# A change to a kernel

A Trainium2 kernel in raw Bass. Each change is traced through the code before it is run; then its result is given, and at the end why.

## The inputs

From the reference program:

~~~python
kernel_name = 'mk_perceiver_d2_seqx_r8_276f8c'
~~~

The reference program's inputs, by name, type and shape:

~~~text
x: float32 [8, 64, 512]
ctx_4096: float32 [8, 1601, 512]
L0_xattn_Wq: float32 [512, 4096]
L0_xattn_bq: float32 [4096]
L0_xattn_Wkv: float32 [512, 2048]
L0_xattn_bkv: float32 [2048]
L0_xattn_Wo: float32 [4096, 512]
L0_xattn_bo: float32 [512]
L0_attn_W_in: float32 [2048, 512]
L0_attn_conv_w: float32 [1024, 4]
L0_attn_conv_b: float32 [1024]
L0_attn_W_x: float32 [64, 1024]
L0_attn_W_dt: float32 [1024, 32]
L0_attn_b_dt: float32 [1024]
L0_attn_A_log: float32 [1024, 16]
L0_attn_D: float32 [1024]
L0_attn_W_out: float32 [512, 1024]
L0_ffn_weight: float32 [512, 512]
L0_ffn_bias: float32 [512]
L1_attn_wq: float32 [512, 512]
L1_attn_wk: float32 [512, 512]
L1_attn_wv: float32 [512, 512]
L1_attn_wo: float32 [512, 512]
L1_ffn_w_gate: float32 [8, 170, 64]
L1_ffn_w_up: float32 [8, 170, 64]
L1_ffn_w_down: float32 [8, 64, 170]
~~~

## The kernel

This version passes the check below. Parts that the changes do not touch are left out, as marked.

~~~python
from contextlib import ExitStack
import numpy as np
import concourse.bass as bass
from concourse import mybir
from concourse.alu_op_type import AluOpType as ALU
F32 = mybir.dt.float32
F32R = mybir.dt.float32r
ACT = mybir.ActivationFunctionType
AX_X = mybir.AxisListType.X
AX_XY = mybir.AxisListType.XY
P = 128
class Scope:
# ... lines 13 to 22 left out
    def sb(self, name, shape, dt=F32):
        return self.stack.enter_context(self.nc.sbuf_tensor(f"{self.name}_{name}", shape, dt))
    def ps(self, name, shape):
        return self.stack.enter_context(self.nc.psum_tensor(f"{self.name}_{name}", shape, F32))
    def sem(self, name):
        self.sems.append(self.nc.alloc_semaphore(f"{self.name}_{name}"))
        return self.sems[-1]
# ... lines 30 to 33 left out
def product(nc, out, left, right, first, last):
    nc.tensor.matmul(out, left[0], right[0], start=first, stop=False)
    nc.tensor.matmul(out, left[0], right[1], start=False, stop=False)
    return nc.tensor.matmul(out, left[1], right[0], start=False, stop=last)
# ... lines 38 to 41 left out
class Context:
    def __init__(self, nc, scope, ctx_t):
        self.nc, self.ctx_t = nc, ctx_t
        _, _, KC, self.S = ctx_t.shape
# ... lines 46 to 59 left out
    def split_first(self, pool):
        for part in (self.hi, self.lo):
            self.nc.gpsimd.memset(part[:, :, self.S:self.SE].bitcast(F32), 0.0).then_inc(self.pad_set, 1)
        pool.wait_ge(self.pad_set, 2)
        for t in range(len(self.TILES)):
# ... lines 65 to 68 left out
            self.nc.gpsimd.tensor_tensor(lo, src, hi.bitcast(F32), ALU.subtract).then_inc(self.lo_set, 1)
class EarlyWeights:
    def __init__(self, nc, scope, wk, wv):
        self.nc, self.wk, self.wv = nc, wk, wv
        _, _, KC, D = wk.shape
# ... lines 74 to 95 left out
class OutputInputs:
    def __init__(self, scope, context, early, o_dram, wo):
        B, _, _, GL = o_dram.shape
        G, H = wo.shape[2:]
# ... lines 100 to 109 left out
def cross_attention(nc, context, early, following, wk, wv, bk, bv, ident, ones, q_dram, o_dram):
    B, _, KC, S = context.ctx_t.shape
    NKV = wk.shape[0]
    D = wk.shape[3]
# ... lines 114 to 116 left out
    NC = -(-S // P)
# ... lines 118 to 142 left out
    with Scope(nc, "xa") as sc:
# ... lines 144 to 149 left out
        v_hi, v_lo = sc.sb("v_hi", [P, NC, 2 * D], F32R), sc.sb("v_lo", [P, NC, 2 * D], F32R)
# ... lines 151 to 242 left out
        def _(pool):
# ... lines 244 to 261 left out
            def split_ctx(b, n):
                for t, (c, w) in enumerate(TILES):
# ... lines 264 to 270 left out
                    nc.gpsimd.tensor_tensor(lo, raw, hi.bitcast(F32), ALU.subtract).then_inc(ctx_lo_set, 1)
            def low(b, j, start=0):
                for p in range(start, NP):
                    pool.wait_ge(hi_set, unit(b, j) * NP + p + 1)
                    nc.gpsimd.tensor_tensor(by_chunk(pt_lo, p), scored(j, p).rearrange("p g q c -> p g c q"),
                                            by_chunk(pt_hi, p).bitcast(F32), ALU.subtract).then_inc(lo_set, 1)
            def sum_low(b, j):
                pool.wait_ge(sum_hi_set, unit(b, j) + 1)
                nc.gpsimd.tensor_tensor(sum_lo[:, :], sums[:, 1, :], sum_hi[:, :].bitcast(F32),
                                        ALU.subtract).then_inc(sum_lo_set, 1)
# ... lines 281 to 403 left out
        def _(act):
# ... lines 405 to 410 left out
            def value_tile(b, j, g):
# ... lines 412 to 415 left out
                nc.scalar.activation(v_hi[0:r, 2 * g:2 * g + m, :],
                                     kv_ps[0:r, n % 2, 0:m * 2 * D].rearrange("p (c d) -> p c d", c=m),
                                     ACT.Copy).then_inc(kv_hi, 1)
            def copies(b, j, start, until):
                for g in range(start, until):
# ... lines 421 to 423 left out
                    nc.scalar.activation(st[0:r, j % 2, g, :, 0:m].rearrange("p q c -> p c q"),
                                         s_ps[0:r, g % NSLOT, 0:m * NQ].rearrange("p (c q) -> p c q", c=m),
                                         ACT.Copy).then_inc(s_free, 1)
# ... lines 427 to 435 left out
            def high(b, j, p):
                act.wait_ge(exp_set, unit(b, j) * NP + p + 1)
                act.wait_ge(o_full, unit(b, j) + 1)
                nc.scalar.activation(by_chunk(pt_hi, p), scored(j, p).rearrange("p g q c -> p g c q"),
                                     ACT.Copy).then_inc(hi_set, 1)
            def sum_high(b, j):
# ... lines 442 to 445 left out
                nc.scalar.activation(sum_hi[:, :], sums[:, 1, :], ACT.Copy).then_inc(sum_hi_set, 1)
# ... lines 447 to 509 left out
        def _(dve):
            def key_tile(b, j, t):
# ... lines 512 to 514 left out
                nc.vector.scalar_tensor_tensor(
                    out=k_lo[:, c:c + w], in0=kv_ps[:, n % 2, 0:w], scalar=bk_sb[:, j % NKV:j % NKV + 1],
                    in1=k_hi[:, c:c + w].bitcast(F32), op0=ALU.add, op1=ALU.subtract).then_inc(kv_free, 1)
            def value_tile(b, j, g):
# ... lines 519 to 522 left out
                nc.vector.tensor_tensor(v_lo[0:r, 2 * g:2 * g + m, :],
                                        kv_ps[0:r, n % 2, 0:m * 2 * D].rearrange("p (c d) -> p c d", c=m),
                                        v_hi[0:r, 2 * g:2 * g + m, :].bitcast(F32),
                                        ALU.subtract).then_inc(kv_free, 1)
# ... lines 527 to 572 left out
            def low(b, j, p):
                dve.wait_ge(hi_set, unit(b, j) * NP + p + 1)
                nc.vector.tensor_tensor(by_chunk(pt_lo, p), scored(j, p).rearrange("p g q c -> p g c q"),
                                        by_chunk(pt_hi, p).bitcast(F32), ALU.subtract).then_inc(lo_dve, 1)
# ... lines 577 to 640 left out
    def __init__(self, eng, sem, start=0):
        self.eng, self.sem, self.count = eng, sem, start
# ... lines 643 to 646 left out
def layernorm_transposed(nc, name, x_sb, xt_hi, xt_lo, ident, load=None, prepare=None, eps=1e-5, batches=None):
    _, RT, H = x_sb.shape
    KC = H // P
    with Scope(nc, name) as sc:
# ... lines 651 to 678 left out
        def _(dve):
            step = Chain(dve, own)
            nc.vector.memset(eps_sb[:, :], eps).then_inc(eps_set, 1)
            def inverse(r):
# ... lines 683 to 685 left out
                nc.vector.tensor_scalar(xn[:, r, :], x_sb[:, r, :], mv[:, r, 0:1], rstd[:, r:r + 1],
                                        ALU.subtract, ALU.mult).then_inc(xn_set, 1)
# ... lines 688 to 697 left out
        def _(act):
# ... lines 699 to 703 left out
            for r in range(RT):
                act.wait_ge(t_full, r + 1)
                nc.scalar.activation(rows(xt_hi, r), bank(r), ACT.Copy).then_inc(hi_set, 1)
# ... lines 707 to 713 left out
class RowNorm:
    def __init__(self, nc, scope, x_sb, xt_hi, xt_lo, ident, t_ps, eps=1e-5):
        self.nc, self.x_sb, self.xt_hi, self.xt_lo, self.ident, self.t_ps, self.eps = (
            nc, x_sb, xt_hi, xt_lo, ident, t_ps, eps)
        _, RT, H = x_sb.shape
        self.RT, self.KC = RT, H // P
# ... lines 720 to 737 left out
    def scaled(self, dve, r):
# ... lines 739 to 741 left out
        self.nc.vector.tensor_scalar(self.xn[:, r, :], self.x_sb[:, r, :], self.mv[:, r, 0:1], self.rstd[:, r:r + 1],
                                     ALU.subtract, ALU.mult).then_inc(self.xn_set, 1)
# ... lines 744 to 754 left out
    def high(self, act, r):
        act.wait_ge(self.turned, r + 1)
        self.nc.scalar.activation(self.rows(self.xt_hi, r), self.bank(r), ACT.Copy).then_inc(self.xt_hi_set, 1)
# ... lines 758 to 767 left out
def queries(nc, x_sb, ident, xt_hi, xt_lo, wq, bq, q_dram, context, early):
    NKV, _, KC, GD = wq.shape
    D = P
    G = GD // D
    B = q_dram.shape[0]
    R = xt_hi.shape[2]
    with Scope(nc, "q") as sc:
# ... lines 775 to 820 left out
        def _(act):
# ... lines 822 to 824 left out
            def weights(j0, i):
                act.wait_ge(w_in[i], (j0 + 2) * 8)
                act.wait_ge(q_full, (j0 + i + 1) * G)
                nc.scalar.activation(w_hi[:, i], raw[:, i], ACT.Copy).then_inc(w_hi_set, 1)
# ... lines 829 to 836 left out
        def _(dve):
            def low(n, i):
                dve.wait_ge(w_hi_set, n + 1)
                nc.vector.tensor_tensor(w_lo[:, i], raw[:, i], w_hi[:, i].bitcast(F32),
                                        ALU.subtract).then_inc(w_lo_set, 1)
# ... lines 842 to 860 left out
def attention_output(nc, x_sb, early, o_dram, wo, bo):
    B, NKV, D, GL = o_dram.shape
    G, H = wo.shape[2:]
    L = GL // G
    RT = B * L // P
    with Scope(nc, "wo") as sc:
# ... lines 867 to 883 left out
        def _(sp):
            sp.dma_start(bo_sb[:, :], bo.rearrange("(a n) -> a n", a=1).broadcast_to([P, H])).then_inc(bias_in, 16)
# ... lines 886 to 896 left out
        def _(act):
            with act.Fori(0, NKV // 2) as h:
                j0 = 2 * h
                for i in range(2):
                    act.wait_ge(a_in[i], (h + 1) * IN[i])
                    act.wait_ge(used, j0 + i + 1)
                    for g in range(G):
                        nc.scalar.activation(heads(o_hi, i)[:, g], spread(i)[:, g], ACT.Copy)
                        nc.scalar.activation(w_hi[:, i, g], weight(i, g), ACT.Copy).then_inc(hi_set, 1)
        @block.vector
        def _(dve):
            dve.sem_inc(lo_set, 2 * G)
            with dve.Fori(0, NKV // 2) as h:
                j0 = 2 * h
                for i in range(2):
                    for g in range(G):
# ... lines 913 to 915 left out
                        nc.vector.tensor_tensor(w_lo[:, i, g], weight(i, g), w_hi[:, i, g].bitcast(F32),
                                                ALU.subtract).then_inc(lo_set, 1)
# ... lines 918 to 925 left out
        def _(pe):
            pe.sem_inc(used, 2)
            def pair(j0, first, last):
                for i in range(2):
                    for g in range(G):
                        pe.wait_ge(lo_set, (j0 + i + 2) * G + g + 1)
                        for r in range(RT):
                            rs = slice(r * P, (r + 1) * P)
# ... lines 934 to 945 left out
def mamba_project(nc, x_sb, ident, xt_hi, xt_lo, w_in, conv_w, conv_b, w_x, u_sb, gate_sb, ssm_sb, B):
    DC, _, _, KC, _ = w_in.shape
    K = conv_w.shape[2]
    N = w_x.shape[2]
    R = xt_hi.shape[2]
    RT = R // P
    L = R // B
    with Scope(nc, "mp") as sc:
# ... lines 954 to 990 left out
        def _(pe):
            def ssm(c):
# ... lines 993 to 995 left out
                for r in range(RT):
                    rs = slice(r * P, (r + 1) * P)
# ... lines 998 to 1000 left out
            for c in range(DC):
                pe.wait_ge(w_lo_set, c + 1)
                for part in range(2):
                    if c >= 2:
                        pe.wait_ge((x_read, gate_read)[part], c - 1)
# ... lines 1006 to 1015 left out
        def _(act):
            def weights(c):
# ... lines 1018 to 1020 left out
                nc.scalar.activation(w_hi[:, c % 2], raw[:, c % 2], ACT.Copy).then_inc(w_hi_set, 1)
            def silu(c):
# ... lines 1023 to 1028 left out
                nc.scalar.activation(u_hi[:, c % 2], u_sb[:, c, :], ACT.Copy).then_inc(u_hi_set, 1)
            act.wait_ge(pad_set, 1)
            for c in range(DC):
# ... lines 1032 to 1036 left out
                nc.scalar.activation(xpad[:, c % 2, :, K - 1:], xg_ps[:, 2 * (c % 2), :].rearrange("p (b l) -> p b l", b=B),
                                     ACT.Copy).then_inc(x_read, 1)
# ... lines 1039 to 1044 left out
        def _(dve):
            step = Chain(dve, conv)
            def u_low(c):
                dve.wait_ge(u_hi_set, c + 1)
                nc.vector.tensor_tensor(u_lo[:, c % 2], u_sb[:, c, :], u_hi[:, c % 2].bitcast(F32),
                                        ALU.subtract).then_inc(u_lo_set, 1)
            dve.wait_ge(small_in, 48)
            for c in range(DC + 1):
                if 0 < c < DC:
                    dve.wait_ge(w_hi_set, c + 1)
                    nc.vector.tensor_tensor(w_lo[:, c % 2], raw[:, c % 2], w_hi[:, c % 2].bitcast(F32),
                                            ALU.subtract).then_inc(w_lo_set, 1)
# ... lines 1057 to 1084 left out
def mamba_parameters(nc, ssm_sb, u_sb, w_dt, b_dt, a_log, d_skip, ident, b_all, b_diag, c_all, dt_sb, dtu, a_sb, dk, work,
                     bc_dram, b_in, c_in, eps=1e-6):
    _, RT, N = ssm_sb.shape
    NS, DC, R = c_all.shape[1], dt_sb.shape[1], dt_sb.shape[2]
    RANK = N - 2 * NS
    HN = NS // len(b_in)
    with Scope(nc, "mr") as sc:
# ... lines 1092 to 1110 left out
        def _(sp):
# ... lines 1112 to 1119 left out
            for h in range(NS // HN):
                for at, (t, sem) in enumerate(((b_all, b_in), (c_all, c_in))):
# ... lines 1122 to 1128 left out
        def _(pool):
# ... lines 1130 to 1132 left out
            nc.gpsimd.tensor_tensor(wd_lo[:, :], wd_raw[0:RANK, :], wd_hi[0:RANK, :].bitcast(F32),
                                    ALU.subtract).then_inc(wd_set, 1)
# ... lines 1135 to 1146 left out
        def _(dve):
# ... lines 1148 to 1155 left out
            for i, (a, n) in enumerate(segments):
                for to in ((0, RANK) if i == 0 else (RANK + a,)):
                    nc.vector.tensor_tensor(nrm[:, :, to:to + n], ssm_sb[:, :, a:a + n],
                                            ms[:, :, i:i + 1].broadcast_to([P, RT, n]), ALU.mult).then_inc(nrm_set, 1)
# ... lines 1160 to 1162 left out
            nc.vector.tensor_tensor(n_both[RANK:2 * RANK, :], t_ps[RANK:2 * RANK, :], n_both[RANK:2 * RANK, :].bitcast(F32),
                                    ALU.subtract).then_inc(n_lo_set, 1)
# ... lines 1165 to 1189 left out
        def _(act):
# ... lines 1191 to 1193 left out
            nc.scalar.activation(n_both[:, :], t_ps[0:2 * RANK, :], ACT.Copy).then_inc(n_hi_set, 1)
# ... lines 1195 to 1206 left out
def mamba_scan(nc, u_sb, gate_sb, b_all, b_diag, c_all, b_in, c_in, dt_sb, dtu, a_sb, dk, d_bu, h_c, w_out, wo_raw, ident):
    DC, R = dt_sb.shape[1:]
    NS = c_all.shape[1]
    RT = b_diag.shape[2]
    DB, HN, B, L = d_bu.shape[1:]
    NH = NS // HN
# ... lines 1213 to 1228 left out
    with Scope(nc, "ms") as sc:
# ... lines 1230 to 1233 left out
        next_in, zero_set, dtu_set, da_set, dbu_set, dbu_full, h_set, hc_dve, hc_pool, y_full, y_out, y_set = (
            sc.sem(n) for n in ("next_in", "zero_set", "dtu_set", "da_set", "dbu_set", "dbu_full", "h_set",
# ... lines 1236 to 1255 left out
        def _(act):
# ... lines 1257 to 1271 left out
            def keep_turned(c):
# ... lines 1273 to 1275 left out
                nc.scalar.activation(dtu_t[:, c % 2], y_ps[:, c % 2, :].rearrange("p (r d) -> p r d", r=RT),
                                     ACT.Copy).then_inc(dtu_t_set, 1)
            act.wait_ge(zero_set, 1)
# ... lines 1279 to 1288 left out
        def _(pool):
# ... lines 1290 to 1303 left out
            nc.gpsimd.memset(zero[:, :, :, :], 0.0).then_inc(zero_set, 1)
# ... lines 1305 to 1403 left out
def mamba_output(nc, x_sb, y_sb, raw, following):
    DC, R = y_sb.shape[1:]
    H = raw.shape[2]
    RT = R // P
    with Scope(nc, "mo") as sc:
# ... lines 1409 to 1418 left out
        def _(act):
            for c in range(DC):
                nc.scalar.activation(y_hi[:, c, :], y_sb[:, c, :], ACT.Copy).then_inc(hi_set, 1)
                nc.scalar.activation(w_hi[:, c, :], raw[:, c, :], ACT.Copy).then_inc(hi_set, 1)
        @block.vector
        def _(dve):
            for c in range(DC):
                dve.wait_ge(hi_set, 2 * c + 2)
                nc.vector.tensor_tensor(y_lo[:, c, :], y_sb[:, c, :], y_hi[:, c, :].bitcast(F32), ALU.subtract)
                nc.vector.tensor_tensor(w_lo[:, c, :], raw[:, c, :], w_hi[:, c, :].bitcast(F32),
                                        ALU.subtract).then_inc(lo_set, 1)
# ... lines 1430 to 1434 left out
        def _(pe):
            for c in range(DC):
                pe.wait_ge(lo_set, c + 1)
                for r in range(RT):
                    rs = slice(r * P, (r + 1) * P)
# ... lines 1440 to 1443 left out
def mamba(nc, x_sb, ident, B, w_in, conv_w, conv_b, w_x, w_dt, b_dt, a_log, d_skip, w_out,
          following):
    RT = x_sb.shape[1]
    H = x_sb.shape[2]
    R = RT * P
    DC = w_in.shape[0]
    NS = a_log.shape[2]
    with Scope(nc, "mamba") as sc:
        u_sb, gate_sb = sc.sb("u", [P, DC, R]), sc.sb("gate", [P, DC, R])
        wo_raw = sc.sb("wo_raw", [P, DC, H])
        with Scope(nc, "mamba_a") as sc1:
            ssm_sb = sc1.sb("ssm", [P, RT, w_x.shape[2]])
            with Scope(nc, "mamba_x") as sc2:
                xt_hi, xt_lo = sc2.sb("xt_hi", [P, H // P, R], F32R), sc2.sb("xt_lo", [P, H // P, R], F32R)
# ... lines 1458 to 1474 left out
class TernaryWeights:
    def __init__(self, nc, scope, w, bias):
        self.nc, self.w, self.bias = nc, w, bias
        KC, H = w.shape[1:]
        self.tern_r = scope.sb("tern_r", [P, KC, H], F32R)
        self.tot, self.scale = scope.sb("tot", [P, 2]), scope.sb("scale", [P, 1])
        self.part, self.few = scope.sb("part", [P, 2]), scope.sb("few", [P, 1])
# ... lines 1482 to 1487 left out
    def make(self, dve):
        nc, raw, neg, tern, part = self.nc, self.raw, self.neg, self.tern, self.part
# ... lines 1490 to 1500 left out
    def totals(self, pe, bank, ones):
        pe.wait_ge(self.part_set, 1)
        self.nc.tensor.matmul(bank[:, 0:2], ones[:, :], self.part[:, :], start=True, stop=True).then_inc(self.tot_full, 1)
# ... lines 1504 to 1512 left out
def ternary_linear(nc, x_sb, xt_hi, xt_lo, weights, ones):
    KC, H = weights.w.shape[1:]
    R = xt_hi.shape[2]
    RT = R // P
    with Scope(nc, "tl") as sc:
# ... lines 1518 to 1538 left out
        def _(pe):
            weights.totals(pe, tot_ps, ones)
            for r in range(RT):
                rs = slice(r * P, (r + 1) * P)
# ... lines 1543 to 1547 left out
def context_attention(nc, x_sb, xt, ctx, ident):
    B, S, H = ctx.shape
    KC, L = xt.shape[1], xt.shape[4]
    BR = P // L
    SE = S + S % 2
    NC = -(-S // P)
# ... lines 1554 to 1569 left out
        for part in range(len(PARTS)):
# ... lines 1571 to 1581 left out
    with Scope(nc, "ca") as sc:
# ... lines 1583 to 1637 left out
        def _(pool):
            def low(b, g):
# ... lines 1640 to 1642 left out
                nc.gpsimd.tensor_tensor(n_lo[0:r, a:z, :], nat[0:r, b % 2, a:z, :],
                                        n_hi[0:r, a:z, :].bitcast(F32), ALU.subtract).then_inc(lo_set, 1)
# ... lines 1645 to 1652 left out
        def _(pe):
# ... lines 1654 to 1663 left out
            def score_part(b, t, part):
                c, w = TILES[t]
                if part == 0:
# ... lines 1667 to 1669 left out
                for k in range(KC)[PARTS[part]]:
# ... lines 1671 to 1679 left out
                if part == len(PARTS) - 1:
# ... lines 1681 to 1703 left out
            def step(b, has1, has2):
# ... lines 1705 to 1707 left out
                if has1:
                    for kind, at, part in SCORES:
                        if kind == "s":
                            score_part(b + 1, at, part)
# ... lines 1712 to 1746 left out
        def _(act):
            def high(b, c):
                r = rows(c)
                act.wait_ge(t_full, b * NC + c + 1)
                nc.scalar.activation(t_hi[:, :, c * P:c * P + r], transposed(c, r), ACT.Copy).then_inc(t_hi_set, 1)
            def natural(b, g):
                hi, src = natural_high(act, b, g)
                nc.scalar.activation(hi, src, ACT.Copy).then_inc(hi_act, 1)
            def step(b, has1, has2):
# ... lines 1756 to 1758 left out
                if has1:
                    for kind, at, part in SCORES:
# ... lines 1761 to 1776 left out
                if has1:
                    for g, a, z, r, last in pt_parts():
                        act.wait_ge(pt_full, (b + 1) * NB + g + 1)
                        nc.scalar.activation(pt[0:r, a:z, 0, :], bank(g, a, z, r), ACT.Copy).then_inc(pt_hi_set, 1)
# ... lines 1781 to 1785 left out
        def _(dve):
            parts = list(pt_parts())
            def low(b, c):
                r = rows(c)
                dve.wait_ge(t_hi_set, b * NC + c + 1)
                nc.vector.tensor_tensor(t_lo[:, :, c * P:c * P + r], transposed(c, r),
                                        t_hi[:, :, c * P:c * P + r].bitcast(F32), ALU.subtract).then_inc(t_free, 1)
            def natural_low(b, g):
# ... lines 1794 to 1798 left out
                nc.vector.tensor_tensor(n_lo[0:r, a:z, :], nat[0:r, b % 2, a:z, :],
                                        n_hi[0:r, a:z, :].bitcast(F32), ALU.subtract).then_inc(lo_last, 1)
# ... lines 1801 to 1808 left out
            def inverse(b):
                p, _ = place(b)
                dve.wait_ge(exp_set, b + 1)
                nc.vector.reciprocal(rden[p, b % BR:b % BR + 1], den[:, :]).then_inc(rden_set, 1)
            def residual(b):
# ... lines 1814 to 1816 left out
                for part in range(2):
                    if part:
                        dve.wait_ge(x_part, b + 1)
                    end = nc.vector.scalar_tensor_tensor(
                        out=x_sb[p, r, :], in0=c_ps[part * L:(part + 1) * L, :], scalar=rden[p, b % BR:b % BR + 1],
                        in1=x_sb[p, r, :], op0=ALU.mult, op1=ALU.add)
                    end.then_inc(c_free if part else x_part, 1)
            def step(b, has1, has2):
# ... lines 1825 to 1828 left out
                if has1:
                    for kind, at, part in SCORES:
                        if kind == "t":
                            low(n, at)
                        elif part == len(PARTS) - 1:
# ... lines 1834 to 1847 left out
                if has1:
                    for at, (g, a, z, r, last) in enumerate(parts):
                        dve.wait_ge(pt_hi_set, n * len(parts) + at + (1 if last else 2))
                        ins = nc.vector.tensor_tensor(pt[0:r, a:z, 1, :], bank(g, a, z, r),
                                                      pt[0:r, a:z, 0, :].bitcast(F32), ALU.subtract)
# ... lines 1853 to 1861 left out
class OctonionWeights:
    def __init__(self, nc, scope, given):
# ... lines 1864 to 1867 left out
        KC = given["sign_in"].shape[1]
        self.O, self.D8, self.KC, self.MAIN = O, D8, KC, given["w_down"].shape[0]
# ... lines 1870 to 1878 left out
        self.part, self.tot = scope.sb("part", [P, 4]), scope.sb("tot", [P, 4])
        self.scale, self.half, self.nhalf = (scope.sb(n, [P, 3]) for n in ("scale", "half", "nhalf"))
        self.w_in = [scope.sem(f"w_in{i}") for i in range(4)]
        self.sign_in_set, self.zero_set, self.part_set, self.tot_full, self.own, self.own_up, \
            self.own_down, self.up_tern, self.gate_tern, self.late_set, self.left_set, self.down_tern, self.down_set = (
            scope.sem(n) for n in ("sign_in_set", "zero_set", "part_set", "tot_full", "own", "own_up",
# ... lines 1885 to 1898 left out
    def zero(self, eng):
        eng.memset(self.rest[:, :, :, :], 0.0).then_inc(self.zero_set, 1)
    def load(self, sp):
# ... lines 1902 to 1908 left out
        sp.wait_ge(self.zero_set, 1)
# ... lines 1910 to 1912 left out
    def magnitude(self, act, spare, i):
# ... lines 1914 to 1920 left out
        self.nc.scalar.activation(spare[:, 0:w.shape[1]], w, ACT.Abs,
                                  accum_out=self.part[:, i:i + 1]).then_inc(self.part_set, 1)
    def totals(self, pe, bank, ones):
        pe.wait_ge(self.part_set, 4)
        self.nc.tensor.matmul(bank[:, 0:4], ones[:, :], self.part[:, :], start=True, stop=True).then_inc(self.tot_full, 1)
# ... lines 1926 to 1938 left out
    def ternary(self, step, w, spare, at):
        w = w.rearrange("p k o -> p (k o)")
        step(self.nc.vector.scalar_tensor_tensor(out=w, in0=w, scalar=self.half[:, at:at + 1], in1=spare[:, 0:w.shape[1]],
                                                 op0=ALU.is_gt, op1=ALU.subtract))
    def permuted(self, eng, out, src, sign, mask):
        n = out.shape[2]
        if mask == 0:
            return eng.tensor_tensor(out, src, sign.unsqueeze(2).broadcast_to([out.shape[0], 8, n]), ALU.mult)
# ... lines 1947 to 1949 left out
        for v in range(8):
# ... lines 1951 to 1953 left out
            to = (slice(None), *(x if b else slice(None) for x, b in zip(v, bits)))
            frm = (slice(None), *(1 - x if b else slice(None) for x, b in zip(v, bits)))
            sg = g[to]
            end = eng.tensor_tensor(o[to], s[frm], sg.unsqueeze(len(sg.shape)).broadcast_to([*sg.shape, n]), ALU.mult)
# ... lines 1958 to 1967 left out
    def spread_block(self, i, c):
        for kc in range(self.KC):
            end = self.nc.scalar.activation(self.main(i)[:, kc, c], self.raw[i][:, c ^ (2 * kc), 0:self.MAIN], ACT.Copy,
# ... lines 1971 to 1979 left out
def self_attention(nc, x_sb, xt_hi, xt_lo, w_qkv, w_o, rotary, head_mask, causal, ident, ones, B, NH, weights):
    RT, H = x_sb.shape[1:]
    KC = H // P
    R = RT * P
    L = R // B
    BR = P // L
    HD = H // NH
    HC = P // HD
    HP = P // L
    SCALE = float(HD) ** -0.5
    with Scope(nc, "sa") as top:
        qz_hi, qz_lo = (t[:, 0:RT * KC * BR * P].rearrange("p (r k b c) -> p r k b c", r=RT, k=KC, b=BR)
                        for t in weights.tern)
        kt_hi, kt_lo = (top.sb(n, [P, RT, KC, P], F32R) for n in ("kt_hi", "kt_lo"))
        v_hi, v_lo = (top.sb(n, [P, B, H], F32R) for n in ("v_hi", "v_lo"))
        hm, cm = top.sb("hm", [P, HC]), top.sb("cm", [P, L])
        with Scope(nc, "sa1") as sc:
            raw = sc.sb("raw", [P, 2, KC, H])
            w_hi, w_lo = sc.sb("w_hi", [P, 3, KC, H], F32R), sc.sb("w_lo", [P, 3, KC, H], F32R)
            rot = sc.sb("rot", [P, 3])
            w_in = [sc.sem(f"w_in{i}") for i in range(3)]
# ... lines 2001 to 2007 stand in the diff
                sp.dma_start(rot[:, :], rotary).then_inc(small_in, 16)
                sp.dma_start(hm[:, :], head_mask).then_inc(small_in, 16)
                sp.dma_start(cm[:, :], causal).then_inc(small_in, 16)
            def prepare(pool):
# ... lines 2012 to 2018 stand in the diff
            v_ps = sc.ps("v_ps", [P, 2, 512])
# ... lines 2020 to 2027 stand in the diff
                sp.dma_start(raw[:, 0], w_qkv[2]).then_inc(w_in[2], 16)
            @block.gpsimd
            def _(pool):
                nc.gpsimd.memset(qz_hi[:, :, :, :, :].bitcast(F32), 0.0).then_inc(zero_set, 1)
# ... lines 2032 to 2044 stand in the diff
                    pe.wait_ge(r_set, 2 * n + 2)
                    if n >= 2:
                        pe.wait_ge(t_free, n - 1)
                    for k in range(KC):
                        end = nc.tensor.transpose(t_ps[:, n % 2, k * P:(k + 1) * P], r_sb[:, n % 2, k * P:(k + 1) * P],
                                                  ident[:, :])
                    end.then_inc(t_full, 1)
                for n, (i, r) in enumerate(units):
                    pe.wait_ge(w_lo_set, i + 1)
                    if n >= 2:
                        pe.wait_ge(r_set, 2 * n - 2)
                    for k in range(KC):
                        rs = slice(r * P, (r + 1) * P)
                        end = product(nc, p_ps[:, n % 2, :], (xt_hi[:, k, rs], xt_lo[:, k, rs]),
                                      (w_hi[:, i, k, :], w_lo[:, i, k, :]), k == 0, k == KC - 1)
                    end.then_inc(p_full, 1)
                    if n > 0:
# ... lines 2062 to 2074 stand in the diff
                i, r = units[n]
                if i:
                    return [(kt_hi[:, r], kt_lo[:, r], bank.rearrange("p (k c) -> p k c", k=KC))]
                v = bank.rearrange("p (k b l) -> p b k l", k=KC, b=BR)
                return [(qz_hi[:, r, :, b, b * L:(b + 1) * L], qz_lo[:, r, :, b, b * L:(b + 1) * L], v[:, b])
                        for b in range(BR)]
            @block.scalar
            def _(act):
                for i in range(1, 3):
                    act.wait_ge(w_in[i], 16)
                    nc.scalar.activation(w_hi[:, i], raw[:, i % 2], ACT.Copy).then_inc(w_hi_set, 1)
                act.wait_ge(small_in, 48)
                act.wait_ge(zero_set, 2)
                def high(n):
                    act.wait_ge(t_full, n + 1)
                    for hi, _, src in turned(n, t_ps[:, n % 2, :]):
                        end = nc.scalar.activation(hi, src, ACT.Copy)
                    end.then_inc(t_hi_set, 1)
                for n in range(len(units)):
                    act.wait_ge(p_full, n + 1)
                    if n >= 2:
                        act.wait_ge(r_set, 2 * n - 2)
                    nc.scalar.activation(a_sb[:, n % 2, :], p_ps[:, n % 2, :], ACT.Copy,
                                         scale=rot[:, 0:1]).then_inc(a_set, 1)
                    if n > 0:
# ... lines 2100 to 2109 stand in the diff
                for i in range(1, 3):
                    dve.wait_ge(w_hi_set, i + 1)
                    nc.vector.tensor_tensor(w_lo[:, i], raw[:, i % 2], w_hi[:, i].bitcast(F32),
                                            ALU.subtract).then_inc(w_lo_set, 1)
                dve.wait_ge(small_in, 48)
                def low_part(n):
                    dve.wait_ge(t_hi_set, n + 1)
                    for hi, lo, src in turned(n, t_ps[:, n % 2, :]):
                        end = nc.vector.tensor_tensor(lo, src, hi.bitcast(F32), ALU.subtract)
                    end.then_inc(t_free, 1)
                for n in range(len(units)):
                    src = p_ps[:, n % 2, :].rearrange("p (m e) -> p e m", e=2)
                    a = a_sb[:, n % 2, :].rearrange("p (m e) -> p e m", e=2)
                    out = r_sb[:, n % 2, :].rearrange("p (m e) -> p e m", e=2)
                    dve.wait_ge(a_set, n + 1)
                    if n >= 2:
                        dve.wait_ge(t_full, n - 1)
                    nc.vector.scalar_tensor_tensor(out=out[:, 0], in0=src[:, 1], scalar=rot[:, 2:3], in1=a[:, 0],
                                                   op0=ALU.mult, op1=ALU.add).then_inc(r_set, 1)
                    nc.vector.scalar_tensor_tensor(out=out[:, 1], in0=src[:, 0], scalar=rot[:, 1:2], in1=a[:, 1],
                                                   op0=ALU.mult, op1=ALU.add).then_inc(r_set, 1)
# ... lines 2131 to 2141 stand in the diff
        wo_hi, wo_lo = top.sb("wo_hi", [P, KC, H], F32R), top.sb("wo_lo", [P, KC, H], F32R)
        with Scope(nc, "sa2") as sc:
            kb_hi, kb_lo = (sc.sb(n, [P, 2, BR, HC, L], F32R) for n in ("kb_hi", "kb_lo"))
            NS = 3
            s_sb = sc.sb("s_sb", [P, NS, HC, L])
            nmx, sm, rs_ = sc.sb("nmx", [P, 2, HC]), sc.sb("sm", [P, 2, HC]), sc.sb("rs", [P, 2, HC])
            pt_hi, pt_lo = (sc.sb(n, [P, 2, HC // HP, P], F32R) for n in ("pt_hi", "pt_lo"))
            s_ps = sc.ps("s_ps", [P, 2, 512])
            t_ps = sc.ps("t_ps", [P, 2, 512])
            o_ps = sc.ps("o_ps", [L, 2, BR, 512])
            kb_hi_set, kb_lo_set, s_full, s_read, d_set, e_set, r_set, p_set, t_full, t_hi_set, t_lo_set = (
# ... lines 2153 to 2160 left out
            def wide(t):
                return t.unsqueeze(2).broadcast_to([P, HC, L])
            def blocks(eng, out, kt, n, sem):
                r, c = units[n]
                for b in range(BR):
                    end = eng.tensor_tensor(out[:, n % 2, b], kt[:, r, c, b * L:(b + 1) * L].bitcast(F32).unsqueeze(1)
                                            .broadcast_to([P, HC, L]), wide(hm[:, :]), ALU.mult)
# ... lines 2168 to 2173 left out
            def _(pool):
                blocks(nc.gpsimd, kb_hi, kt_hi, 0, kb_hi_set)
                weights.zero(nc.gpsimd)
                for n in range(NU + 1):
# ... lines 2178 to 2186 left out
                    if 2 <= n < 2 + KC:
                        k = n - 2
                        pool.wait_ge(wo_hi_set, 1)
                        nc.gpsimd.tensor_tensor(wo_lo[:, k, :], wo_raw[:, k, :], wo_hi[:, k, :].bitcast(F32),
                                                ALU.subtract).then_inc(wo_lo_set, 1)
            @block.tensor
            def _(pe):
                def scores(n):
# ... lines 2195 to 2199 left out
                    for b in range(BR):
                        end = product(nc, s_ps[:, n % 2, :], (qz_hi[:, r, c, b, :], qz_lo[:, r, c, b, :]),
                                      (kb_hi[:, n % 2, b].rearrange("p h l -> p (h l)"),
                                       kb_lo[:, n % 2, b].rearrange("p h l -> p (h l)")), b == 0, b == BR - 1)
                    end.then_inc(s_full, 1)
                def attend(n):
# ... lines 2206 to 2209 left out
                    for i in range(HC // HP):
                        end = nc.tensor.transpose(t_ps[:, n % 2, i * P:(i + 1) * P],
                                                  s_sb[:, n % NS, i * HP:(i + 1) * HP, :].rearrange("p h l -> p (h l)"),
                                                  ident[:, :])
                    end.then_inc(t_full, 1)
                def values(n):
# ... lines 2216 to 2219 left out
                    for b in range(BR):
                        for i in range(HC // HP):
                            cs = slice(c * P + i * HP * HD, c * P + (i + 1) * HP * HD)
                            ls = slice(b * L, (b + 1) * L)
                            end = product(nc, o_ps[:, r % 2, b, cs], (pt_hi[:, n % 2, i, ls], pt_lo[:, n % 2, i, ls]),
                                          (v_hi[:, r * BR + b, cs], v_lo[:, r * BR + b, cs]), True, True)
# ... lines 2226 to 2237 left out
            def high(act, n):
# ... lines 2239 to 2241 left out
                nc.scalar.activation(pt_hi[:, n % 2].rearrange("p i c -> p (i c)"), t_ps[:, n % 2, :],
                                     ACT.Copy).then_inc(t_hi_set, 1)
            @block.scalar
            def _(act):
                act.wait_ge(wo_in, 16)
                nc.scalar.activation(wo_hi[:, :, :], wo_raw[:, :, :], ACT.Copy).then_inc(wo_hi_set, 1)
# ... lines 2248 to 2261 left out
            def _(dve):
                def softmax(n):
# ... lines 2264 to 2267 left out
                    ins = nc.vector.scalar_tensor_tensor(
                        out=s, in0=s_ps[:, n % 2, :].rearrange("p (h l) -> p h l", h=HC), scalar=SCALE,
                        in1=cm[:, :].unsqueeze(1).broadcast_to([P, HC, L]), op0=ALU.mult, op1=ALU.add)
# ... lines 2271 to 2276 left out
                def low(n):
                    dve.wait_ge(t_hi_set, n + 1)
                    nc.vector.tensor_tensor(pt_lo[:, n % 2].rearrange("p i c -> p (i c)"), t_ps[:, n % 2, :],
                                            pt_hi[:, n % 2].rearrange("p i c -> p (i c)").bitcast(F32),
                                            ALU.subtract).then_inc(t_lo_set, 1)
                def output(r):
                    dve.wait_ge(o_full, (r + 1) * KC)
                    nc.vector.tensor_copy(o_sb[:, r * BR:(r + 1) * BR, :], o_ps[:, r % 2]).then_inc(o_free, 1)
# ... lines 2285 to 2300 left out
        with Scope(nc, "sa3") as sc:
# ... lines 2302 to 2306 left out
            norm = RowNorm(nc, sc, x_sb, xt_hi, xt_lo, ident, t_ps)
# ... lines 2308 to 2315 left out
            def _(pe):
                def project(r):
                    pe.wait_ge(lo_set, r + 1)
                    rs = slice(r * P, (r + 1) * P)
                    for k in range(KC):
                        end = product(nc, ps[:, r, :], (ot_hi[:, k, rs], ot_lo[:, k, rs]),
                                      (wo_hi[:, k, :], wo_lo[:, k, :]), k == 0, k == KC - 1)
                    end.then_inc(done, 1)
                for r in range(RT):
                    for k in range(KC):
                        for b in range(BR):
                            o = k * P + b * L
                            end = nc.tensor.transpose(t_ps[:, r, o:o + L], o_sb[:, r * BR + b, k * P:(k + 1) * P],
# ... lines 2329 to 2337 left out
            def _(act):
                for r in range(RT):
                    act.wait_ge(t_full, r + 1)
                    nc.scalar.activation(ot_hi[:, :, r * P:(r + 1) * P], t_ps[:, r, :].rearrange("p (k c) -> p k c", k=KC),
                                         ACT.Copy).then_inc(hi_set, 1)
# ... lines 2343 to 2357 left out
            def _(dve):
                step = Chain(dve, weights.own_up)
                def low(r):
                    dve.wait_ge(hi_set, r + 1)
                    rs = slice(r * P, (r + 1) * P)
                    nc.vector.tensor_tensor(ot_lo[:, :, rs], t_ps[:, r, :].rearrange("p (k c) -> p k c", k=KC),
                                            ot_hi[:, :, rs].bitcast(F32), ALU.subtract).then_inc(lo_set, 1)
# ... lines 2365 to 2390 left out
def octonion_ffn(nc, x_sb, xt_hi, xt_lo, weights):
    RT, H = x_sb.shape[1:]
    KC, FC, width, scale = weights.KC, weights.FC, weights.width, weights.scale
    R = RT * P
    with Scope(nc, "fo") as sc:
# ... lines 2396 to 2408 left out
        def _(pe):
            def down(c):
# ... lines 2411 to 2413 left out
                for r in range(RT):
                    rs = slice(r * P, (r + 1) * P)
                    t = tern_d[0:w, c].rearrange("p k o -> p (k o)")
                    nc.tensor.matmul(ps[:, r, :], h_hi[0:w, c % 2, rs], t, start=c == 0, stop=False)
                    end = nc.tensor.matmul(ps[:, r, :], h_lo[0:w, c % 2, rs], t, start=False, stop=c == FC - 1)
# ... lines 2419 to 2422 left out
            for c in range(FC):
                w = width(c)
                for i in range(2):
                    if c >= 2:
                        pe.wait_ge((g_set, u_read)[i], c - 1)
                    for k in range(KC):
# ... lines 2429 to 2434 left out
                        nc.tensor.matmul(o, t, xt_hi[:, k, :], start=k == 0, stop=False)
                        end = nc.tensor.matmul(o, t, xt_lo[:, k, :], start=False, stop=k == KC - 1)
# ... lines 2437 to 2442 left out
        def _(act):
            def high(c):
# ... lines 2445 to 2448 left out
                nc.scalar.activation(h_hi[0:w, c % 2, :], h_sb[0:w, c % 2, :], ACT.Copy).then_inc(h_hi_set, 1)
# ... lines 2450 to 2462 left out
        def _(dve):
            step = Chain(dve, weights.own_down)
            rest = weights.rest[:, :, :, :].rearrange("p c k o -> p (c k) o")
            for part in (weights.down[:, :, :], rest):
                weights.below(step, part, spare, 2)
                weights.ternary(step, part, spare, 2)
                dve.sem_inc(weights.down_tern, 1)
            def low(c):
                w = width(c)
                dve.wait_ge(h_hi_set, c + 1)
                nc.vector.tensor_tensor(h_lo[0:w, c % 2, :], h_sb[0:w, c % 2, :], h_hi[0:w, c % 2, :].bitcast(F32),
                                        ALU.subtract).then_inc(h_lo_set, 1)
# ... lines 2475 to 2492 left out
def attention_constants(L, HD):
    step = np.arange(P) % L
    angle = step.astype(np.float32)
    return {
        "rotary": np.stack([np.cos(angle), np.sin(angle), -np.sin(angle)], 1),
        "head_mask": (np.arange(P)[:, None] // HD == np.arange(P // HD)).astype(np.float32),
# ... lines 2499 to 2510 left out
def perceiver(nc, x, ctx, ctx_t, identity, xa, ma, fl, sa, of, out):
    B = ctx.shape[0]
    _, RT, H = x.shape
    R = RT * P
# ... lines 2515 to 2518 left out
    with Scope(nc, "all") as sc:
# ... lines 2520 to 2530 left out
        def normalised(name, stage, plain=True):
            with Scope(nc, name) as s:
                xt_hi, xt_lo = s.sb("xt_hi", [P, H // P, R], F32R), s.sb("xt_lo", [P, H // P, R], F32R)
# ... lines 2534 to 2561 left out
def kernel(**inputs):
# ... lines 2563 to 2567 left out
    def rows(w, shape=None):
# ... lines 2569 to 2571 left out
    B, L, H = i["x"].shape
    S = i["ctx_4096"].shape[1]
    NKV, D, NH = 8, 128, 32
# ... lines 2575 to 2647 left out
~~~

## The check

Each version is built for the chip and then run in the instruction-level simulator with its race detector on. The run must end, and the outputs must be finite and agree with the reference within bounds. A version can fail by a data race, a semaphore race, a deadlock, NaN or inf, wrong values, a read of memory that it has not written, or a refusal by the build. The simulator fills memory that was never written with NaN and refuses most reads of bytes that still belong to an earlier tile.

## Change 1, to the kernel above

~~~diff
--- before.py
+++ after.py
@@ -2001,7 +2001,7 @@
             small_in, w_hi_set, w_lo_set, p_full, a_set, r_set, zero_set, t_full, t_hi_set, t_free = (
                 sc.sem(n) for n in ("small_in", "w_hi_set", "w_lo_set", "p_full", "a_set", "r_set",
                                     "zero_set", "t_full", "t_hi_set", "t_free"))
-            xd_set, v_full, v_hi_set, v_free = (sc.sem(n) for n in ("xd_set", "v_full", "v_hi_set", "v_free"))
+            v_full, v_near_set, v_hi_set, v_free = (sc.sem(n) for n in ("v_full", "v_near_set", "v_hi_set", "v_free"))
             def load(sp):
                 for i in range(2):
                     sp.dma_start(raw[:, i], w_qkv[i]).then_inc(w_in[i], 16)
@@ -2012,7 +2012,7 @@
                 pool.wait_ge(w_in[0], 16)
                 split_on_pool(nc, pool, w_hi[:, 0], w_lo[:, 0], raw[:, 0], w_hi_set, 1).then_inc(w_lo_set, 1)
             layernorm_transposed(nc, "sa_ln", x_sb, xt_hi, xt_lo, ident, load, prepare)
-            xd = sc.sb("xd", [P, 2, 2, KC, HP, L], F32R)
+            v_near = sc.sb("v_near", [P, 2, H], F32R)
             a_sb = sc.sb("a_sb", [P, 2, H])
             r_sb = sc.sb("r_sb", [P, 2, H])
             p_ps = sc.ps("p_ps", [P, 2, 512])
@@ -2020,8 +2020,8 @@
             t_ps = sc.ps("t_ps", [P, 2, 512])
             block = sc.block()
             units = [(i, r) for r in range(RT) for i in range(2)]
-            def of_part(t, h):
-                return t[h * L:(h + 1) * L].rearrange("p (m h d) -> p m h d", h=HP, d=HD)[:, :, h]
+            def of_heads(t, part, h):
+                return t[part * L:(part + 1) * L].rearrange("p (m h d) -> p m h d", h=HP, d=HD)[:, :, h]
             @block.sync
             def _(sp):
                 sp.wait_ge(w_lo_set, 1)
@@ -2032,13 +2032,6 @@
                 nc.gpsimd.memset(qz_lo[:, :, :, :, :].bitcast(F32), 0.0).then_inc(zero_set, 1)
                 nc.gpsimd.memset(v_hi[:, :, :].bitcast(F32), 0.0).then_inc(zero_set, 1)
                 nc.gpsimd.memset(v_lo[:, :, :].bitcast(F32), 0.0).then_inc(zero_set, 1)
-                for b in range(B):
-                    if b >= 2:
-                        pool.wait_ge(v_full, b - 1)
-                    for i, t in enumerate((xt_hi, xt_lo)):
-                        nc.gpsimd.tensor_scalar(xd[:, b % 2, i], t[:, :, b * L:(b + 1) * L].bitcast(F32).unsqueeze(2)
-                                                .broadcast_to([P, KC, HP, L]), 1.0, 1.0,
-                                                ALU.mult, ALU.mult).then_inc(xd_set, 1)
             @block.tensor
             def _(pe):
                 def transposes(n):
@@ -2062,13 +2055,13 @@
                         transposes(n - 1)
                 transposes(len(units) - 1)
                 pe.wait_ge(w_lo_set, 3)
-                for b in range(B):
-                    if b >= 2:
-                        pe.wait_ge(v_free, b - 1)
-                    pe.wait_ge(xd_set, 2 * b + 2)
+                for r in range(RT):
+                    if r >= 2:
+                        pe.wait_ge(v_hi_set, r - 1)
+                        pe.wait_ge(v_free, r - 1)
                     for k in range(KC):
-                        rows = [xd[:, b % 2, i, k].rearrange("p h l -> p (h l)") for i in range(2)]
-                        end = product(nc, v_ps[:, b % 2, :], rows,
+                        rs = slice(r * P, (r + 1) * P)
+                        end = product(nc, v_ps[:, r % 2, :], (xt_hi[:, k, rs], xt_lo[:, k, rs]),
                                       (w_hi[:, 2, k, :], w_lo[:, 2, k, :]), k == 0, k == KC - 1)
                     end.then_inc(v_full, 1)
             def turned(n, bank):
@@ -2100,10 +2093,15 @@
                         high(n - 1)
                 high(len(units) - 1)
                 act.wait_ge(zero_set, 4)
-                for b in range(B):
-                    act.wait_ge(v_full, b + 1)
-                    for h in range(HP):
-                        end = nc.scalar.activation(of_part(v_hi[:, b, :], h), of_part(v_ps[:, b % 2, :], h), ACT.Copy)
+                for r in range(RT):
+                    act.wait_ge(v_full, r + 1)
+                    if r >= 2:
+                        act.wait_ge(v_free, r - 1)
+                    nc.scalar.activation(v_near[:, r % 2, :], v_ps[:, r % 2, :], ACT.Copy).then_inc(v_near_set, 1)
+                    for b in range(BR):
+                        for h in range(HP):
+                            end = nc.scalar.activation(of_heads(v_hi[:, r * BR + b, :], h, h),
+                                                       of_heads(v_ps[:, r % 2, :], b, h), ACT.Copy)
                     end.then_inc(v_hi_set, 1)
             @block.vector
             def _(dve):
@@ -2131,11 +2129,14 @@
                     if n > 0:
                         low_part(n - 1)
                 low_part(len(units) - 1)
-                for b in range(B):
-                    dve.wait_ge(v_hi_set, b + 1)
-                    for h in range(HP):
-                        end = nc.vector.tensor_tensor(of_part(v_lo[:, b, :], h), of_part(v_ps[:, b % 2, :], h),
-                                                      of_part(v_hi[:, b, :], h).bitcast(F32), ALU.subtract)
+                dve.wait_ge(zero_set, 4)
+                for r in range(RT):
+                    dve.wait_ge(v_near_set, r + 1)
+                    for b in range(BR):
+                        for h in range(HP):
+                            end = nc.vector.tensor_tensor(of_heads(v_lo[:, r * BR + b, :], h, h),
+                                                          of_heads(v_ps[:, r % 2, :], b, h),
+                                                          of_heads(v_near[:, r % 2, :], b, h).bitcast(F32), ALU.subtract)
                     end.then_inc(v_free, 1)
         o_sb = top.sb("o_sb", [L, B, H])
         weights.place(top)
~~~

### Trace

1. Hunks in order.
   - Semaphores: `xd_set` goes, `v_near_set` comes.
   - Buffers: `xd` `[P, 2, 2, KC, HP, L]` goes, `v_near` `[P, 2, H]` F32R comes.
   - Helper: `of_part(t, h)` becomes `of_heads(t, part, h)`, with the partition block chosen apart from head parity.
   - Pool: the `xd` loop, with its wait on `v_full` and its increments of `xd_set`, is removed.
   - PE: the value loop runs over `r`, reads `xt_hi`/`xt_lo` directly, writes `v_ps[:, r % 2, :]`, and waits on `v_hi_set` and `v_free`.
   - ACT: writes `v_near`, increments `v_near_set`, then makes BR*HP copies into `v_hi` and increments `v_hi_set`.
   - DVE: waits on `zero_set` 4 and on `v_near_set`, then makes BR*HP subtractions into `v_lo` and increments `v_free`.

2. Shapes. `o_ps` is `[L, 2, BR, 512]`, with `s_ps` and `t_ps` taking two banks each. The printed `(h l)` view of `kb_hi` must match the 512 columns of `s_ps`, so HC*L = 512. The `r_sb` slices and 512-wide banks suggest H = 512 and KC = 4. With NH = 32, HD = 16 and HC = 8, so L = 64, BR = HP = 2. The value of RT is not printed; both RT = 2 and RT > 2 are considered.

3. Does the value arithmetic survive? Before, `v_ps` row `h*L + l` held token l of batch b, duplicated over h. Now stationary `xt_hi[:, k, rs]` is 128 by 128, and row `b*L + l` holds token l of batch `r*BR + b`. For r = 0, b = 1, h = 0, ACT reads partitions 64..127, even head columns, and writes partitions 0..63 of `v_hi[:, 1, :]`. That is the old content at the old place. b = 0, h = 1 sends 0..63 to 64..127, odd heads. The last r fills batches `r*2` and `r*2+1`, up to B-1. All four combinations are covered, and the zeros of the other parity come from the Pool memsets.

4. Is the low part consistent? `v_near` and `v_hi` are both ACT copies of the same PSUM word to F32R, hence the same rounding. DVE subtracts `v_near` from `v_ps` and writes the shifted rows of `v_lo`. Values agree.

5. Are the operands legal? The DVE subtraction has one PSUM input and one SBUF input, both starting at `b*L`; only the output is at `h*L`. There are not two SBUF inputs in different quadrants, nor two PSUM inputs. The passing `residual` already moves `c_ps[part * L:(part + 1) * L, :]` to the partitions `p` of `x_sb`. The matmul output is one bank of 512 fp32. `v_near` takes 4 KiB against 8 KiB for `xd`, so space shrinks.

6. Who fills `xt_hi`/`xt_lo` for PE? They come from `layernorm_transposed`, before this block, and the unit loop of the same PE already reads them. The removed Pool loop was the only user of `xd_set`, and no printed wait on it remains.

7. Zero fills. Pool issues the memsets of `qz_hi`, `qz_lo`, `v_hi` and `v_lo`, four increments of `zero_set`. ACT waits for 4 before `v_hi`. DVE now waits for 4 itself before `v_lo`, which it needs because `v_near_set` alone is its other gate. All four increments are required for the value 4, so this wait is unambiguous.

8. Reuse of slots. r = 0 and r = 1 use slots 0 and 1 with no PE wait. At r = 2, if it exists, PE waits `v_hi_set >= 1` and `v_free >= 1`: ACT's last copy and DVE's last subtraction of r = 0, both readers of bank 0. ACT waits `v_free >= 1` before overwriting `v_near` slot 0. For the last r the counts are r-1 with the same pairing. DVE needs `v_near_set` r+1, which ACT emits before any later wait. No cycle: ACT r needs only DVE r-2. Write-after-read on the bank and on `v_near` is ordered.

9. Can ACT and DVE be in one `v_ps` bank together? Trip r = 0: PE finishes, `v_full` = 1. ACT performs the `v_near` copy and `v_near_set` = 1 on its completion. The DVE wait is `dve.wait_ge(v_near_set, r + 1)`, now met. DVE starts reading `of_heads(v_ps[:, 0, :], 0, 0)`, partitions 0..63 of bank 0. ACT's next instructions are the four `v_hi` copies, and the first reads `of_heads(v_ps[:, 0, :], 0, 0)`, the same bank and quadrants. No wait stands between them: ACT's only waits in the trip are `v_full` and, for r >= 2, `v_free` r-1, which concerns an older trip. DVE does not wait on `v_hi_set` at all; that wait was in the deleted line `dve.wait_ge(v_hi_set, b + 1)`.

10. Does read against read matter? The Trainium skill's page "PSUM — Partial Sum Buffer" states that ScalarE reading and VectorE reading one bank × quadrant together raises `PSUM_COLLISION`, reads against reads included, even on the same bytes, and that readers mostly get wrong data. Column parity gives no separation, since the whole bank counts. Quadrants separate only b = 0 from b = 1, and nothing holds the two engines on different b: both go in the order b = 0, then b = 1.

11. Is that hazard respected elsewhere in this kernel? `low_part` waits for `t_hi_set`, which ACT gives after its last read of the unit. In `context_attention` DVE waits for `pt_hi_set` at `(1 if last else 2)`, one part further when the part is not the last, which looks like holding back until ACT has left the shared bank. The old value loop gave the same order through `v_hi_set`.

12. Other trips. The middle and last r repeat the overlap in bank `r % 2`. If DVE is late from `low_part(len(units) - 1)`, the timing may move, but still nothing orders the pairs. Across trips, ACT r+1 uses the other bank, so the conflict is inside a trip.

13. Weighing. Values, zeroing, slot reuse, operands and space hold. The one fault is the unordered ACT copies into `v_hi` and DVE subtractions, both reading `v_ps[:, r % 2, :]` after `v_near_set`. It is met first at r = 0. The forecast is a PSUM bank conflict reported as a data race; the remaining doubt is whether the detector counts two reads.

Verdict before the run: it fails with a data race (chance of passing: 14 in 100).

### Result

The version failed with a data race.

~~~text
PsumBankConflict: PSUM bank conflict (core 0): DVE READ(sa1_v_ps) and the earlier Activation READ(sa1_v_ps) both use PSUM bank 2, partitions 0-31, and nothing orders them: the earlier instruction is Activation instruction #2327 and engine DVE is only synchronized with Activation instructions through #2325.
Prior Instruction I-31193 : ACT Activation out=[dt.float32r@sa_v_hi_set+262160:[[4096, 64], [32, 16], [1, 16]]] in=[dt.float32@sa1_v_ps_set+16:[[1024, 64], [32, 16], [1, 16]], 0, 1, 0] func=ActivationFunctionType.Copy 
Current Instruction I-31275 : DVE TensorTensor wait:S[sa1_v_near_set]>=1 out=[dt.float32r@sa_v_lo_set:[[4096, 64], [32, 16], [1, 16]]] in=[dt.float32@sa1_v_ps_set:[[1024, 64], [32, 16], [1, 16]], dt.float32@sa1_v_near_set:[[1024, 64], [32, 16], [1, 16]]] op=AluOpType.subtract 
~~~

## Trying a fix

Step 9 found this fault. The message's DVE TensorTensor #I-31275, gated by `S[sa1_v_near_set]>=1`, meets Activation #2327, a `v_hi` copy, in PSUM bank 2, partitions 0-31. A repair must order the subtractions after the last copy, whose completion increments `v_hi_set`.

~~~diff
--- before.py
+++ after.py
@@ -2133,4 +2133,5 @@
                 for r in range(RT):
                     dve.wait_ge(v_near_set, r + 1)
+                    dve.wait_ge(v_hi_set, r + 1)
                     for b in range(BR):
                         for h in range(HP):
~~~

ACT increments `v_hi_set` at its last `v_hi` copy of trip r, so every ACT read of bank `r % 2` precedes the DVE reads. The count is one per trip, as in the old loop. ACT trip r needs at most `v_free` at r - 1, so no cycle arises, and its next trip uses the other bank. No space is added. A fault hidden behind this message, perhaps in a left-out line, is the remaining risk. Chance of passing: 93 in 100.

The patched version passed the check.

The run confirms that the added `dve.wait_ge(v_hi_set, r + 1)` cures the fault; the patched version was not run on a chip. It gives up the early start after `v_near_set`, whose wait is now implied. The cause's "must order the subtractions after the last copy" is too strong: another place to mend is the source of the `v_hi` copies, which could be `v_near`, behind a wait on `v_near_set`.

## Why change 1 failed

The rule is that two engines may not use one PSUM bank × quadrant unordered, two reads included; the PSUM page of the Trainium skill states it, and the check applies it. Before the change `dve.wait_ge(v_hi_set, b + 1)` kept DVE behind ACT's last read.

A chip would be exposed too: that page reports error 1004 and mostly wrong read data when such reads overlap (this kernel was not run there).

The trace in hindsight. Step 9 decided it, with step 10 supplying the rule for two reads. The run settles the doubt in step 13 about whether the detector counts reads.

Step 6 is false in "the only user of `xd_set`": PE waited on it as well, in the removed `pe.wait_ge(xd_set, 2 * b + 2)`. Nothing depends on that. Step 7 is false in saying that DVE "needs" its own wait on `zero_set`: ACT waits for `zero_set` 4 before its first `v_near` copy, so `v_near_set` already implies the four memsets, as `v_hi_set` did for the old loop. The wait is redundant and harmless. In the patched version `pe.wait_ge(v_hi_set, r - 1)` is redundant too, since `v_free` now implies it.

Step 2 took H = 512 as suggested by the printed bank widths, derived HD and L from it, and left RT open. The message's `v_near` row of 1024 = 2 × H gives H = 512, and its `v_hi` row of 4096 = B × H then gives B = 8, so with L = 64 RT = 4; its pattern of 64 partitions, step 32 and run 16 agrees with L = 64 and HD = 16. The waits for `r >= 2` are therefore exercised by the run that passed.

To carry over. When a wait is moved to an earlier increment, list every access that another engine makes after that increment to the same PSUM bank and quadrant, reads included. Check that each one is ordered against the waiting engine's accesses, either before them by what that engine waits for or after them by a wait of the other engine.
